# A change to a kernel

A Trainium2 kernel in Tile for eight cores. Each change is traced through the code before it is run; then its result is given, and at the end why.

## The inputs

From the reference program:

~~~python
kernel_name = 'mk_cond_seq_d1_seqx_r2_4a9d24'
~~~

The reference program's inputs, by name, type and shape, before any split over the cores:

~~~text
x: bfloat16 [2, 2048, 512]
cond_1024: bfloat16 [2, 512]
L0_cond_w_scale: bfloat16 [512, 512]
L0_cond_w_offset: bfloat16 [512, 512]
L0_cond_wq: bfloat16 [512, 512]
L0_cond_wk: bfloat16 [512, 512]
L0_cond_wv: bfloat16 [512, 512]
L0_cond_wo: bfloat16 [512, 512]
L0_cond_mlp_ln_scale: bfloat16 [512]
L0_cond_w1: bfloat16 [512, 2048]
L0_cond_w2: bfloat16 [2048, 512]
~~~

## The kernel

This version passes the check below. Parts that the changes do not touch are left out, as marked.

~~~python
import numpy as np
from concourse import mybir
import concourse.bass as bass
AF = mybir.ActivationFunctionType
OP = mybir.AluOpType
AX = mybir.AxisListType
f32 = mybir.dt.float32
bf16 = mybir.dt.bfloat16
f16 = mybir.dt.float16
L, D, NH, KD, MLP = 2048, 512, 16, 32, 2048
NT = L // 128
NCH = 4
SC = float(1.0 / np.sqrt(512.0))
SHIFT = 70.0
VS = 2.0 ** -10
EPS = 1e-5
GROUPS = [list(range(8))]
LAG = 3
PAIRS = {1, 3, 5, 7, 9, 11, 24, 37} | {32 * c + d for c in (1, 2) for d in (8, 15, 18, 21, 24, 27, 29, 31, 33)} | {96 + d for d in (8, 15, 19, 23, 27)}
LAST = ((0, 256), (256, 384), (384, 512))
LO, HI = 2.0 ** -112, 1e34
def input_shard_spec():
    return {}
def _rope_tables():
    inv = (10000.0 ** (-np.arange(0, KD, 2, dtype=np.float32) / KD)).astype(np.float32)
    ang = np.arange(L, dtype=np.float32)[:, None] * inv[None, :]
    c, s = np.cos(ang), np.sin(ang)
    cos = np.tile(np.repeat(c, 2, axis=1).T, (4, 1))
    sin = np.tile(np.stack([-s, s], axis=2).reshape(L, KD).T, (4, 1))
    tab = np.stack([cos, sin], axis=1).astype(np.float16)
    return np.ascontiguousarray(tab.reshape(128, 2, NCH, 512).transpose(2, 0, 1, 3))
def _exact_path(tc, ins, out, rope_dram, ident_dram, mask_dram):
    nc = tc.nc
# ... lines 34 to 39 left out
    ):
        ident = cp.tile([128, 128], f16, name="xident")
        nc.sync.dma_start(ident[:], ident_dram[:, :])
        identb = cp.tile([128, 128], bf16, name="xidentb")
        nc.vector.tensor_copy(identb[:], ident[:])
        mask = cp.tile([128, 4], f32, name="xmask")
        nc.sync.dma_start(mask[:], mask_dram[:, :])
        nhalf = cp.tile([128, 1], f32, name="xnhalf")
        nc.vector.memset(nhalf[:], -0.5)
        lnw = cp.tile([128, 4], bf16, name="xlnw")
        nc.sync.dma_start(lnw[:], ins["L0_cond_mlp_ln_scale"][:].rearrange("(k p) -> p k", p=128))
        hT = cp.tile([128, 4, L], f16, name="xhT")
        qk = [cp.tile([128, 4, L], f16, name=f"xqk{m}") for m in range(2)]
        Vx = cp.tile([128, NT, 512], bf16, name="xV")
        qm = cp.tile([128, L], f16, name="xqm")
        yall = hT[:].rearrange("p k l -> p (k l)").rearrange("p (t c) -> p t c", c=512)
        def stats(xin):
            st = wp.tile([128, 6], f32, name="xst", tag="xst")
            nc.vector.bn_stats(st[:], xin)
            mv = wp.tile([128, 2], f32, name="xmv", tag="xmv")
            nc.vector.bn_aggr(mv[:], st[:])
            ve = wp.tile([128, 1], f32, name="xve", tag="xve")
            nc.vector.tensor_scalar(ve[:], mv[:, 1:2], EPS, None, OP.add)
            rs = wp.tile([128, 1], f32, name="xrs", tag="xrs")
            nc.gpsimd.tensor_tensor(rs[:], ve[:], nhalf[:], OP.pow)
            return mv, rs
        def transposed(src, idt, dt, dst):
            tp = pp.tile([128, 4, 128], dt, name="xtp", tag="xb", bufs=2)
            for k in range(4):
                nc.tensor.transpose(tp[:, k, :], src[:, 128 * k:128 * k + 128], idt[:])
            nc.vector.tensor_copy(dst, tp[:])
        with tc.For_i(0, 2) as bb:
            xb = x[bass.ds(bb, 1), :, :].rearrange("o l d -> (o l) d")
            condT = wp.tile([128, 4], bf16, name="xcond", tag="xcond")
            nc.sync.dma_start(condT[:], cond[bass.ds(bb, 1), :].rearrange("o (k p) -> p (o k)", p=128))
            mods = []
            for nm in ("L0_cond_w_scale", "L0_cond_w_offset"):
                w = wp.tile([128, 4, 512], bf16, name="xwm", tag="xwm")
                nc.sync.dma_start(w[:], wv3(nm))
                ps = pp.tile([128, 512], f32, name="xps", tag="xa", bufs=2)
                cb_ = wp.tile([128, 4, 128], bf16, name="xcb", tag="xcb")
                nc.vector.tensor_copy(cb_[:], condT[:].unsqueeze(2).to_broadcast([128, 4, 128]))
                for k in range(4):
                    nc.tensor.matmul(ps[:], cb_[:, k, :], w[:, k, :], start=(k == 0), stop=(k == 3))
                md = wp.tile([128, 512], f32, name="xmd", tag=f"xmd{len(mods)}", bufs=1)
                nc.vector.tensor_copy(md[:], ps[:])
                mods.append(md)
            with tc.For_i(0, NT) as t:
                xt = wp.tile([128, 512], bf16, name="xxt", tag="xxt")
                nc.sync.dma_start(xt[:], xb[bass.ds(t * 128, 128), :])
                mv, rs = stats(xt[:])
                h = wp.tile([128, 512], f32, name="xh", tag="xh")
                nc.vector.tensor_scalar(h[:], xt[:], mv[:, 0:1], rs[:], OP.subtract, OP.mult)
                nc.vector.tensor_tensor(h[:], h[:], mods[0][:], OP.mult)
                h16 = wp.tile([128, 512], f16, name="xh16", tag="xh16")
                nc.vector.tensor_tensor(h16[:], h[:], mods[1][:], OP.add)
                transposed(h16, ident, f16, hT[:, :, bass.ds(t * 128, 128)])
            for m, nm in enumerate(("L0_cond_wq", "L0_cond_wk")):
                w = wp.tile([128, 4, 512], bf16, name="xwm", tag="xwm")
                nc.sync.dma_start(w[:], wv3(nm))
                wB = wp.tile([128, 4, 512], bf16, name="xwB", tag="xwB", bufs=1)
# ... lines 101 to 103 left out
                with tc.For_i(0, NCH) as j:
                    rp = wp.tile([128, 2, 512], f16, name="xrp", tag="xrp")
                    nc.sync.dma_start(rp[:], rope_dram[bass.ds(j, 1), :, :, :].rearrange("o p a f -> (o p) a f"))
                    for cb in range(4):
                        ts = []
                        for i, ww in enumerate((w, wB)):
                            ps = pp.tile([128, 512], f32, name="xps", tag="xa", bufs=2)
                            for k in range(4):
                                nc.tensor.matmul(ps[:], ww[:, k, 128 * cb:128 * cb + 128], hT[:, k, bass.ds(j * 512, 512)], start=(k == 0), stop=(k == 3))
                            tt = wp.tile([128, 512], f32, name="xtt", tag=f"xtt{i}")
                            nc.vector.tensor_tensor(tt[:], ps[:], rp[:, i, :], OP.mult)
                            ts.append(tt)
                        nc.vector.tensor_tensor(qk[m][:, cb, bass.ds(j * 512, 512)], ts[0][:], ts[1][:], OP.add)
            w = wp.tile([128, 4, 512], bf16, name="xwm", tag="xwm")
            nc.sync.dma_start(w[:], wv3("L0_cond_wv"))
            with tc.For_i(0, NT) as t:
                ps = pp.tile([128, 512], f32, name="xps", tag="xa", bufs=2)
                for k in range(4):
                    nc.tensor.matmul(ps[:], hT[:, k, bass.ds(t * 128, 128)], w[:, k, :], start=(k == 0), stop=(k == 3))
                nc.vector.tensor_copy(Vx[:, bass.ds(t, 1), :].rearrange("p o c -> p (o c)"), ps[:])
            with tc.For_i(0, 4) as cb:
                with tc.For_i(0, 4) as hh:
                    mk = wp.tile([128, 1], f32, name="xmk", tag="xmk")
                    nc.vector.tensor_copy(mk[:], mask[:, bass.ds(hh, 1)])
                    nc.vector.tensor_scalar(qm[:], qk[0][:, bass.ds(cb, 1), :].rearrange("p o l -> p (o l)"), mk[:], None, OP.mult)
                    with tc.For_i(0, NT) as qt:
                        S = pp.tile([128, L], f32, name="xS", tag="xS", bufs=1)
                        for j in range(4):
                            nc.tensor.matmul(S[:, 512 * j:512 * j + 512], qm[:, bass.ds(qt * 128, 128)],
                                             qk[1][:, bass.ds(cb, 1), 512 * j:512 * j + 512].rearrange("p o l -> p (o l)"), start=True, stop=True)
                        mx = wp.tile([128, 1], f32, name="xmx", tag="xmx")
                        nc.vector.reduce_max(mx[:], S[:], axis=AX.X)
                        nm_ = wp.tile([128, 1], f32, name="xnm", tag="xnm")
                        nc.vector.tensor_scalar(nm_[:], mx[:], -SC, None, OP.mult)
                        P = wp.tile([128, L], bf16, name="xP", tag="xP")
                        sm = wp.tile([128, 1], f32, name="xsm", tag="xsm")
                        nc.scalar.activation(P[:], S[:], AF.Exp, bias=nm_[:], scale=SC, accum_out=sm[:])
                        PT = wp.tile([128, 16, 128], bf16, name="xPT", tag="xPT")
                        for q4 in range(4):
                            transposed(P[:, 512 * q4:512 * q4 + 512], identb, bf16, PT[:, 4 * q4:4 * q4 + 4, :])
                        yp = pp.tile([128, 512], f32, name="xps", tag="xa", bufs=2)
                        for kt in range(NT):
                            nc.tensor.matmul(yp[:, 0:32], PT[:, kt, :], Vx[:, kt, bass.ds(cb * 128 + hh * 32, 32)], start=(kt == 0), stop=(kt == NT - 1))
                        rc = wp.tile([128, 1], f32, name="xrc", tag="xrc")
                        nc.vector.reciprocal(rc[:], sm[:])
                        nc.vector.tensor_scalar(yall[:, bass.ds(qt, 1), bass.ds(cb * 128 + hh * 32, 32)].rearrange("p o c -> p (o c)"),
                                                yp[:, 0:32], rc[:], None, OP.mult)
            wo = wp.tile([128, 4, 512], bf16, name="xwm", tag="xwm")
            nc.sync.dma_start(wo[:], wv3("L0_cond_wo"))
            w1 = cp.tile([128, 4, MLP], bf16, name="xw1")
            nc.sync.dma_start(w1[:], wv3("L0_cond_w1"))
            w2 = cp.tile([128, 16, 512], bf16, name="xw2")
            nc.sync.dma_start(w2[:], wv3("L0_cond_w2"))
            with tc.For_i(0, NT) as t:
                xt = wp.tile([128, 512], bf16, name="xxt", tag="xxt")
                nc.sync.dma_start(xt[:], xb[bass.ds(t * 128, 128), :])
                yT = wp.tile([128, 4, 128], f16, name="xyT", tag="xyT")
                transposed(yall[:, bass.ds(t, 1), :].rearrange("p o c -> p (o c)"), ident, f16, yT[:])
                ps = pp.tile([128, 512], f32, name="xps", tag="xa", bufs=2)
                for k in range(4):
                    nc.tensor.matmul(ps[:], yT[:, k, :], wo[:, k, :], start=(k == 0), stop=(k == 3))
                x1 = wp.tile([128, 512], f32, name="xx1", tag="xx1")
                nc.vector.tensor_tensor(x1[:], ps[:], xt[:], OP.add)
                mv, rs = stats(x1[:])
                h16 = wp.tile([128, 512], f16, name="xh16", tag="xh16")
                nc.vector.tensor_scalar(h16[:], x1[:], mv[:, 0:1], rs[:], OP.subtract, OP.mult)
                h2T = wp.tile([128, 4, 128], f16, name="xh2T", tag="xh2T")
                transposed(h16, ident, f16, h2T[:])
                nc.vector.tensor_tensor(h2T[:], h2T[:], lnw[:].unsqueeze(2).to_broadcast([128, 4, 128]), OP.mult)
                H = pp.tile([128, L], f32, name="xS", tag="xS", bufs=1)
                for m in range(16):
                    for k in range(4):
                        nc.tensor.matmul(H[:, 128 * m:128 * m + 128], w1[:, k, 128 * m:128 * m + 128], h2T[:, k, :], start=(k == 0), stop=(k == 3))
                G = wp.tile([128, 16, 128], f16, name="xG", tag="xG")
                nc.scalar.activation(G[:].rearrange("p a b -> p (a b)"), H[:], AF.Gelu_apprx_tanh)
                ps = pp.tile([128, 512], f32, name="xps", tag="xa", bufs=2)
                for m in range(16):
                    nc.tensor.matmul(ps[:], G[:, m, :], w2[:, m, :], start=(m == 0), stop=(m == 15))
                ot = wp.tile([128, 512], bf16, name="xot", tag="xot")
                nc.vector.tensor_tensor(ot[:], ps[:], x1[:], OP.add)
                nc.sync.dma_start(out[bass.ds(bb, 1), bass.ds(t * 128, 128), :].rearrange("o t d -> (o t) d"), ot[:])
def kernel(tc, ins, outs):
# ... lines 186 to 194 left out
    with tc.sbuf_pool(name="flagp", bufs=1) as fp:
        bad = fp.tile([1, 1], mybir.dt.int32, name="bad")
# ... lines 197 to 200 left out
def _fast_path(tc, ins, out, rope_dram, ident_dram, pid, b, g, bad):
# ... lines 202 to 207 left out
    ):
        ident = cp.tile([128, 128], f16, name="ident")
        condT = cp.tile([128, 4], bf16, name="condT")
        wsc = cp.tile([128, 4, 512], bf16, name="wsc")
        wof = cp.tile([128, 4, 512], bf16, name="wof")
        wraw = cp.tile([128, 4, 3, 128], bf16, name="wraw")
        wpB = cp.tile([128, 4, 2, 128], bf16, name="wpB")
        WA = cp.tile([128, 4, 2, 128], f16, name="WA")
        WP = [cp.tile([128, 4, 2, 128], f16, name=f"WP{h}") for h in range(2)]
        WV = cp.tile([128, 4, 128], f16, name="WV")
        xT0 = cp.tile([128, 8, 1, 4, 64], f16, name="xT0")
        xT13 = cp.tile([128, 3, 4, 8, 64], f16, name="xT13")
        xT = [[xT0[:, :, 0, k, :] for k in range(4)]] + [[xT13[:, j, k, :, :] for k in range(4)] for j in range(3)]
        rope = [cp.tile([128, 2, 512], f16, name=f"rope{j}") for j in range(4)]
        qT = [cp.tile([128, 2, 512], f16, name=f"qT{j}") for j in range(4)]
        kT = [cp.tile([128, 2, 512], f16, name=f"kT{j}") for j in range(4)]
        V = [[cp.tile([128, 4, 2, 33], bf16, name=f"V{j}{p}") for p in range(2)] for j in range(4)]
        wo = cp.tile([128, 4, 512], bf16, name="wo")
        w1 = cp.tile([128, 4, MLP], bf16, name="w1")
        w2 = cp.tile([128, 16, 512], bf16, name="w2")
        lnw = cp.tile([128, 4], bf16, name="lnw")
        xres0 = cp.tile([128, 512], bf16, name="xres0")
        xres13 = cp.tile([128, 3, 512], bf16, name="xres13")
        xres = [xres0[:]] + [xres13[:, j, :] for j in range(3)]
        nhalf = cp.tile([128, 4], f32, name="nhalf")
        sane = cp.tile([128, 8], f32, name="sane")
        ones = cp.tile([128, 1], f16, name="ones")
        mpad = [cp.tile([128, 2, 4, 128], f16, name=f"mpad{j}") for j in range(2)]
        mx = cp.tile([128, NCH, 2, 4, 2], f32, name="mx")
        xo = x[:, :, :].rearrange("b (c r t) d -> b c (r t) d", c=NCH, r=8)
        wr = lambda nm: ins[nm][:, bass.ds(g * 128, 128)].rearrange("(k p) c -> p k c", p=128)
        state = {}
        def open_exchange(*dsts):
            cm = tc.collective(replica_groups=GROUPS, shared_outs=list(dsts), sems=len(dsts))
            state["cm"] = [cm, cm.__enter__(), list(dsts), 0]
        def run_exchange(out_ap, in_ap, **kw):
            cm, cc, dsts, n = state["cm"]
            inc = cc.remote_dma_broadcast_einops(out_ap, in_ap, remote_sem=cc.sems[n], **kw)
            cc.wait_inc(cc.sems[n], inc, acquire=[dsts[n]])
            state["cm"][3] += 1
            if n == len(dsts) - 1:
                cm.__exit__(None, None, None)
        ET = mybir.EngineType
# ... lines 251 to 264 left out
        def loads_late():
            nc.sync.dma_start(rope[0][:], rope_dram[0])
            nc.sync.dma_start(wraw[:, :, 2, :], wr("L0_cond_wv"))
            for j in range(1, 4):
                nc.sync.dma_start(rope[j][:], rope_dram[j])
        w2v = ins["L0_cond_w2"][:, :].rearrange("(k p) c -> p k c", p=128)
        def load_wo():
            nc.sync.dma_start(lnw[:], ins["L0_cond_mlp_ln_scale"][:].rearrange("(k p) -> p k", p=128))
            nc.sync.dma_start(wo[:], ins["L0_cond_wo"][:, :].rearrange("(k p) c -> p k c", p=128))
        def load_w1(k):
            nc.sync.dma_start(w1[:, k, :], ins["L0_cond_w1"][128 * k:128 * k + 128, :])
        def load_w2(k):
            nc.sync.dma_start(w2[:, 4 * k:4 * k + 4, :], w2v[:, 4 * k:4 * k + 4, :])
# ... lines 278 to 284 left out
        warm = wp.tile([128, 128], f16, name="warm", tag="warm", bufs=1)
# ... lines 286 to 289 left out
        def swap_pairs(m):
            for h in range(2):
                nc.gpsimd.tensor_copy(wpB[:, :, m, :].rearrange("p k (i h) -> p k i h", h=2)[:, :, :, h],
                                      wraw[:, :, m, :].rearrange("p k (i h) -> p k i h", h=2)[:, :, :, 1 - h])
        def ln_stats(xin):
            st = wp.tile([128, 6], f32, name="st", tag="st", bufs=4)
            nc.vector.bn_stats(st[:], xin)
            mv = wp.tile([128, 2], f32, name="mv", tag="mv", bufs=4)
            nc.vector.bn_aggr(mv[:], st[:])
            ve = wp.tile([128, 1], f32, name="ve", tag="ve", bufs=4)
            nc.vector.tensor_scalar(ve[:], mv[:, 1:2], EPS, None, OP.add)
            rs = wp.tile([128, 1], f32, name="rs", tag="rs", bufs=4)
            nc.gpsimd.tensor_tensor(rs[:], ve[:], nhalf[:, 0:1], OP.pow)
            return mv, rs
        def ln_apply(xin, h2, mv, rs):
            nc.vector.tensor_scalar(h2, xin, mv[:, 0:1], rs[:], OP.subtract, OP.mult)
        def share_norm(c, mvrs):
            xh = wp.tile([128, 512], f16, name="xh", tag="xh", bufs=4)
            ln_apply(xres[c], xh[:], *mvrs)
            return xh
        def send_tile(n):
            return wp.tile([128, 4, 2, n, 4, 64], f16, name="send", tag=f"send{n}", bufs=1)
        def share_tr(xh, bb, tp):
            for k in range(4):
                nc.tensor.transpose(tp[:, k, :], xh[64 * bb:64 * bb + 64, 128 * k:128 * k + 128], ident[64 * bb:64 * bb + 64, 64 * bb:64 * bb + 64])
        def share_one(send, i, xh, bb, cpy):
            tp = pp.tile([128, 4, 64], f16, name="tp", tag="S", bufs=3)
            share_tr(xh, bb, tp)
            cpy(send[:, :, bb, i, :, :], tp[:].unsqueeze(1).to_broadcast([128, 4, 4, 64]))
        def share_both(send, i, xh, cpy):
            tp = pp.tile([128, 2, 4, 4, 64], f16, name="tp", tag="S", bufs=3)
            for bb in range(2):
                share_tr(xh, bb, tp[:, bb, 0, :, :])
            cpy(send[:, :, :, i, :, :].rearrange("p d b k t -> p b d (k t)"),
                tp[:, :, 0, :, :].rearrange("p b k t -> p b (k t)").unsqueeze(2).to_broadcast([128, 2, 4, 256]))
        def share_trigger(i, dst, send):
            if i == 0:
                return xcc.remote_dma_broadcast_einops(dst[:].rearrange("p r c k t -> p r (c k t)"), send[:].rearrange("p d b c k t -> p (d b) (c k t)"),
                                                       remote_sem=xcc.sems[i], rearrange="R p S f -> S p R f")
            return xcc.remote_dma_broadcast_einops(dst[:].rearrange("p c k r t -> p (c k) r t"), send[:].rearrange("p d b c k t -> p (d b) (c k) t"),
                                                   remote_sem=xcc.sems[i], rearrange="R p S q t -> S p q R t")
        def proj_mm(m, j, w, dst):
            for k in range(4):
                nc.tensor.matmul(dst, w[:, k, m, :], xT[j][k], start=(k == 0), stop=(k == 3))
        def rtiles():
            t1 = wp.tile([128, 512], f16, name="t1", tag="t1", bufs=3)
            t2 = wp.tile([128, 512], f16, name="t2", tag="t2", bufs=3)
            return t1, t2
        def rope_half(m, j, h, src, dst):
            nc.vector.scalar_tensor_tensor(dst[:], src, cc_[:, 2 * h + m:2 * h + m + 1], rope[j][:, h, :], OP.add, OP.mult)
        def pad_add(eng, dst, t1, t2, p):
            for jj in range(2):
                h = 2 * p + jj
                eng.tensor_tensor(dst[64 * jj:64 * jj + 32, p, :], t1[32 * h:32 * h + 32, :], t2[32 * h:32 * h + 32, :], OP.add)
        def pad_dma(eng, dst, t1, t2):
            r = wp.tile([128, 512], f16, name="rr", tag="rr", bufs=2)
            eng.tensor_tensor(r[:], t1[:], t2[:], OP.add)
            for h in range(4):
                nc.sync.dma_start(dst[64 * (h % 2):64 * (h % 2) + 32, h // 2, :], r[32 * h:32 * h + 32, :])
        def vproj(j, p, tag="m", bufs=1):
            vp = pp.tile([128, 4, 2, 32], f32, name="vp", tag=tag, bufs=bufs)
# ... lines 351 to 361 left out
        wps = pp.tile([128, 128], f32, name="wps", tag="m", bufs=1)
        def dummy(n):
            for i in range(n):
                nc.tensor.matmul(wps[:], warm[:], warm[:], start=True, stop=True)
# ... lines 366 to 380 left out
        mv3 = wp.tile([128, 3, 2], f32, name="mv3", tag="mv3", bufs=1)
        sts = []
        for j in range(1, 4):
            st = wp.tile([128, 6], f32, name="st", tag="st", bufs=4)
# ... lines 385 to 388 left out
        ve3 = wp.tile([128, 3], f32, name="ve3", tag="ve3", bufs=1)
        nc.vector.tensor_scalar(ve3[:], mv3[:, :, 1], EPS, None, OP.add)
        rs3 = wp.tile([128, 3], f32, name="rs3", tag="rs3", bufs=1)
        nc.gpsimd.tensor_tensor(rs3[:], ve3[:], nhalf[:, 0:3], OP.pow)
        dummy(34)
        modp = pp.tile([128, 8], f32, name="modp", tag="acc", bufs=1)
# ... lines 395 to 399 left out
        scl = cp.tile([128, 4], f32, name="scl")
        nc.vector.tensor_copy(scl[:], modp[:, 0:4])
        def scale_pairs(h, ks=range(4)):
            for k in ks:
                nc.vector.tensor_scalar(WP[h][:, k, :, :].rearrange("q p (m c) -> q m p c", m=2),
                                        (wraw[:, k, 0:2, :], wpB[:, k, :, :])[h].rearrange("q m (p c) -> q m p c", p=2), scl[:, k:k + 1], None, OP.mult)
        scale_pairs(0)
        xh = []
        for j in range(1, 4):
            t = wp.tile([128, 512], f16, name="xh", tag="xh", bufs=4)
            ln_apply(xres[j], t[:], mv3[:, j - 1, :], rs3[:, j - 1:j])
            xh.append(t)
        share_both(snd13, 0, xh[0], act_cp)
        modo = pp.tile([128, 8], f32, name="modo", tag="acc", bufs=1)
# ... lines 414 to 417 left out
        ofs = cp.tile([128, 4], f16, name="ofs")
        nc.vector.tensor_copy(ofs[:], modo[:, 0:4])
        scale_pairs(1, (0, 1))
        cps = pp.tile([128, 8], f32, name="cps", tag="acc", bufs=1)
# ... lines 422 to 424 left out
        cc_ = cp.tile([128, 8], f32, name="cc")
# ... lines 426 to 430 left out
        tp2 = pp.tile([128, 2, 4, 4, 64], f16, name="tp", tag="S", bufs=3)
        for bb in range(2):
            share_tr(xh[1], bb, tp2[:, bb, 0, :, :])
        dve_cp(snd13[:, :, :, 1, :, :].rearrange("p d b k t -> p b d (k t)"),
               tp2[:, :, 0, :, :].rearrange("p b k t -> p b (k t)").unsqueeze(2).to_broadcast([128, 2, 4, 256]))
        share_both(snd13, 2, xh[2], act_cp)
        inc13 = share_trigger(1, xT13, snd13)
        def scale_rest(ms, ks=range(4)):
            for m in ms:
                for k in ks:
                    nc.gpsimd.tensor_scalar(WV[:, k, :] if m == 2 else WA[:, k, m, :], wraw[:, k, m, :], scl[:, k:k + 1], None, OP.mult)
        scale_rest((2,), (0, 1))
        xcc.wait_inc(xcc.sems[0], inc0, acquire=[xT0[:]])
        dummy(6)
        def pair_mm(S, p, h):
            for k in range(4):
                nc.tensor.matmul(S, WP[h][:, k, p, :], xT[0][k], start=(k == 0), stop=(k == 3))
        def pair_pad(p, t1, t2):
            for m in range(2):
                for jj in range(2):
                    src_ = slice(64 * m + 32 * jj, 64 * m + 32 * jj + 32)
                    eng = nc.gpsimd if p == 0 and m == 0 and jj == 0 else nc.vector
                    eng.tensor_tensor((qT, kT)[m][0][64 * jj:64 * jj + 32, p, :], t1[src_, :], t2[src_, :], OP.add)
        SA = pp.tile([128, 512], f32, name="SA", tag="acc", bufs=1)
        SB = pp.tile([128, 2, 512], f32, name="S", tag="S", bufs=3)
        pair_mm(SA[:], 0, 0)
        pair_mm(SB[:, 0, :], 0, 1)
        t1, t2 = rtiles()
        nc.vector.scalar_tensor_tensor(t1[:], SA[:], cc_[:, 4:5], rope[0][:, 0, :], OP.add, OP.mult)
        nc.vector.scalar_tensor_tensor(t2[:], SB[:, 0, :], cc_[:, 5:6], rope[0][:, 1, :], OP.add, OP.mult)
        pair_pad(0, t1, t2)
        scale_rest((2,), (2, 3))
        scale_rest((1, 0))
        def submax(c, p, t):
            qs = slice(128 * t, 128 * t + 128)
            S = pp.tile([128, 2, 512], f32, name="S", tag="S", bufs=3)
            for h in range(2):
                nc.tensor.matmul(S[:, h, :], qT[c][64 * h:64 * h + 64, p, qs], kT[0][64 * h:64 * h + 64, p, :], start=True, stop=True)
            nc.vector.reduce_max(mx[:, c, p, t, :], S[:], axis=AX.X)
        def max_col(c, p):
            nc.vector.tensor_scalar(mpad[c % 2][:, p, :, 32::64], mx[:, c, p, :, :], -1.0, -SHIFT / SC, OP.mult, OP.add)
        def max_add(c, p, tag="m"):
            tq = pp.tile([128, 4, 128], f16, name="tq", tag=tag, bufs=3 if tag == "S" else 1)
            for t in range(4):
                nc.tensor.transpose(tq[:, t, :], mpad[c % 2][:, p, t, :], ident[:])
            nc.vector.tensor_tensor(qT[c][:, p, :], qT[c][:, p, :], tq[:].rearrange("p a b -> p (a b)"), OP.add)
        dummy(30)
        submax(0, 0, 0)
        submax(0, 0, 1)
        vp0 = vproj(0, 0, "acc", 1)
        nc.scalar.activation(V[0][0][:, :, :, 0:32], vp0[:], AF.Copy, scale=VS)
        submax(0, 0, 2)
        xcc.wait_inc(xcc.sems[1], inc13, acquire=[xT13[:]])
        xcm.__exit__(None, None, None)
        recv0 = wp.tile([128, 8, 64], f16, name="recv", tag="recv", bufs=2)
        state["recv", 0] = recv0
        open_exchange(recv0[:])
        def swap_dma(qa):
            qb = wp.tile([128, 512], f16, name="qb", tag="qb", bufs=2)
            for h in range(2):
                nc.sync.dma_start(qb[:].rearrange("(i h) f -> h i f", h=2)[h], qa[:].rearrange("(i h) f -> h i f", h=2)[1 - h])
            return qb
        A1 = pp.tile([128, 512], f32, name="A", tag="m", bufs=1)
        proj_mm(1, 1, WA, A1[:])
        k1a = wp.tile([128, 512], f16, name="qa", tag="qa", bufs=2)
# ... lines 496 to 498 left out
        p1 = [wp.tile([128, 512], f16, name="p1", tag=t, bufs=2) for t in ("ra", "rb")]
        p1t = rtiles()
        def pair1(h):
            S1 = pp.tile([128, 2, 512], f32, name="S", tag="S", bufs=3)
            pair_mm(S1[:, 0, :], 1, h)
            nc.scalar.activation(p1[h][:], S1[:, 0, :], AF.Identity, bias=cc_[:, 6 + h:7 + h])
            nc.gpsimd.tensor_tensor(p1t[h][:], p1[h][:], rope[0][:, h, :], OP.mult)
        pair1(0)
        max_col(0, 0)
        max_add(0, 0, "acc")
        def k_mm(j):
            A = pp.tile([128, 512], f32, name="A", tag="m", bufs=1)
            B = pp.tile([128, 512], f32, name="B", tag="m", bufs=1)
            proj_mm(1, j, WA, A[:])
            proj_mm(1, j, WB, B[:])
            ra, rb = rope_evac(1, A[:], B[:])
            t1, t2 = rtiles()
            nc.gpsimd.tensor_tensor(t1[:], ra[:], rope[j][:, 0, :], OP.mult)
            nc.gpsimd.tensor_tensor(t2[:], rb[:], rope[j][:, 1, :], OP.mult)
            pad_dma(nc.gpsimd, kT[j], t1, t2)
        def v_part(j, p):
            vp = vproj(j, p)
            nc.vector.tensor_scalar(V[j][p][:, :, :, 0:32], vp[:], VS, None, OP.mult)
        def q_half(c, h, m=0):
            if h == 0:
                state["qA", c] = pp.tile([128, 512], f32, name="A", tag="m", bufs=1)
            A = state["qA", c]
            for k in (2 * h, 2 * h + 1):
                nc.tensor.matmul(A[:], WA[:, k, m, :], xT[c][k], start=(k == 0), stop=(k == 3))
            if h == 0:
                return
            qa = wp.tile([128, 512], f16, name="qa", tag="qa", bufs=2)
            nc.vector.tensor_scalar(qa[:], A[:], cc_[:, m:m + 1], None, OP.add)
            state["qk"[m], c] = (qa, swap_dma(qa))
        def q_rope(c):
            qa, qb = state["q", c]
            t1, t2 = rtiles()
            nc.vector.tensor_tensor(t1[:], qa[:], rope[c][:, 0, :], OP.mult)
            nc.vector.tensor_tensor(t2[:], qb[:], rope[c][:, 1, :], OP.mult)
            pad_dma(nc.vector, qT[c], t1, t2)
        def k_rope(j):
            qa, qb = state["k", j]
            t1, t2 = rtiles()
            nc.vector.tensor_tensor(t1[:], qa[:], rope[j][:, 0, :], OP.mult)
            nc.vector.tensor_tensor(t2[:], qb[:], rope[j][:, 1, :], OP.mult)
            pad_add(nc.vector, kT[j], t1, t2, 0)
            pad_add(nc.gpsimd, kT[j], t1, t2, 1)
        steps = [(c, p, kt) for c in range(NCH) for p in range(2) for kt in range(NT)]
        hooks = [[] for _ in range(len(steps) + 1)]
        def at(i, fn, *a):
            hooks[i].append((fn, a))
        def pv(i):
            c, p, kt = steps[i]
            P = state.pop(("P", i))
            if kt == 0:
                state["acc"] = pp.tile([128, 4, 2, 33], f32, name="acc", tag="acc", bufs=1)
            acc = state["acc"]
            for qt in range(4):
                for h in range(2):
                    nc.tensor.matmul(acc[:, qt, h, :], P[:, h, 128 * qt:128 * qt + 128], V[kt // 4][p][:, kt % 4, h, :],
                                     start=(kt == 0 and qt == 0 and h == 0), stop=(kt == NT - 1), skip_group_check=True)
            if kt == NT - 1:
                finish_pair(c, p, acc)
        def finish_pair(c, p, acc):
            if p == 0:
                state["yb"] = wp.tile([128, 4, 128], f16, name="yb", tag="yb", bufs=2)
            yb = state["yb"]
            a0 = wp.tile([128, 8, 33], f32, name="a0", tag="a0", bufs=2)
            nc.vector.tensor_copy(a0[:], acc[:].rearrange("p a b c -> p (a b) c"))
            rc = wp.tile([128, 8], f32, name="rc", tag="rc", bufs=2)
            nc.vector.reciprocal(rc[:], a0[:, :, 32])
            nc.vector.tensor_tensor(yb[:, :, 64 * p:64 * p + 64].rearrange("p a (b c) -> p a b c", c=32),
                                    a0[:, :, 0:32].rearrange("p (a b) c -> p a b c", b=2),
                                    rc[:].rearrange("p (a b) -> p a b", b=2).unsqueeze(3).to_broadcast([128, 4, 2, 32]), OP.mult)
            nc.vector.scalar_tensor_tensor(sane[:], a0[:, :, 32], LO, sane[:], OP.is_ge, OP.mult)
            nc.vector.scalar_tensor_tensor(sane[:], a0[:, :, 32], HI, sane[:], OP.is_le, OP.mult)
        def exchange(c):
            yb = state["yb"]
            ty = pp.tile([128, 4, 128], f16, name="ty", tag="acc" if c == NCH - 1 else "m", bufs=1)
            for qt in range(4):
                nc.tensor.transpose(ty[:, qt, :], yb[:, qt, :], ident[:])
            ys = wp.tile([128, 8, 64], f16, name="ys", tag="ys", bufs=2)
            nc.vector.tensor_scalar(ys[:], ty[:].rearrange("p a (h b) -> p (a h) b", b=64), cv[:], None, OP.add)
            run_exchange(state["recv", c][:], ys[:], rearrange="R p S f -> S p R f")
            if c == 0:
                open_pair(0)
        def m_wo(c, gs=range(4)):
            recv = state["recv", c]
            if 0 in gs:
                state["xp", c] = pp.tile([128, 512], f32, name="xp", tag="m", bufs=1)
            xp = state["xp", c]
            for gg in gs:
                nc.tensor.matmul(xp[:], recv[:, 2 * gg:2 * gg + 2, :], wo[:, gg, :], start=(gg == 0), stop=(gg == 3))
            if 3 not in gs:
                return
            x1 = wp.tile([128, 512], f32, name="x1", tag="x1", bufs=2)
            nc.vector.tensor_tensor(x1[:], xp[:], xres[c], OP.add)
            state["x1", c] = x1
            state["ln", c] = ln_stats(x1[:])
        def m_ln(c):
            h2 = wp.tile([128, 512], f16, name="h2", tag="h2", bufs=2)
            ln_apply(state["x1", c][:], h2[:], *state["ln", c])
            state["h2", c] = h2
        def m_tr(c):
            h2 = state["h2", c]
            th = pp.tile([128, 4, 128], f16, name="th", tag="m", bufs=1)
            for k in range(4):
                nc.tensor.transpose(th[:, k, :], h2[:, 128 * k:128 * k + 128], ident[:])
            hT = wp.tile([128, 4, 128], f16, name="hT", tag="hT", bufs=2)
            nc.vector.tensor_tensor(hT[:], th[:], lnw[:].unsqueeze(2).to_broadcast([128, 4, 128]), OP.mult)
            state["hT", c] = hT
            state["G", c] = wp.tile([128, 16, 128], f16, name="G", tag="G", bufs=2)
        def m_w1(c, m4, ms, last=False):
            hT = state["hT", c]
            if 0 in ms:
                state["hp", c, m4] = pp.tile([128, 512], f32, name="hp", tag="S" if last else "m", bufs=3 if last else 1)
            hp = state["hp", c, m4]
            for mm in ms:
                m = 4 * m4 + mm
                for k in range(4):
                    nc.tensor.matmul(hp[:, 128 * mm:128 * mm + 128], w1[:, k, 128 * m:128 * m + 128], hT[:, k, :],
                                     start=(k == 0), stop=(k == 3))
            if 3 not in ms:
                return
            if last:
                nc.scalar.activation(state["G", c][:, 4 * m4:4 * m4 + 4, :].rearrange("p a b -> p (a b)"), hp[:], AF.Gelu_apprx_tanh)
                return
            hb = wp.tile([128, 512], f16, name="hb", tag="hb", bufs=3)
            nc.vector.tensor_copy(hb[:], hp[:])
            sq = wp.tile([128, 512], f16, name="sq", tag="sq", bufs=2)
            eng = nc.gpsimd
            eng.tensor_tensor(sq[:], hb[:], hb[:], OP.mult)
            eng.tensor_scalar(sq[:], sq[:], 0.044715, 1.0, OP.mult, OP.add)
            eng.tensor_tensor(sq[:], sq[:], hb[:], OP.mult)
            state["hb", c, m4] = (hb, sq)
        def m_gelu(c, m4, part=2):
            hb, sq = state["hb", c, m4]
            if part != 1:
                nc.scalar.activation(sq[:], sq[:], AF.Tanh, scale=float(np.sqrt(2.0 / np.pi)))
            if part == 0:
                return
            nc.vector.scalar_tensor_tensor(state["G", c][:, 4 * m4:4 * m4 + 4, :].rearrange("p a b -> p (a b)"), sq[:], 1.0, hb[:], OP.add, OP.mult)
        def m_w2(c, m8):
            if m8 == 0:
                state["op", c] = pp.tile([128, 512], f32, name="op", tag="m", bufs=1)
            op = state["op", c]
            for m in range(2 * m8, 2 * m8 + 2):
                nc.tensor.matmul(op[:], state["G", c][:, m, :], w2[:, m, :], start=(m == 0), stop=(m == 15))
        def m_out(c):
            ot = wp.tile([128, 512], bf16, name="ot", tag="ot", bufs=2)
            nc.vector.scalar_tensor_tensor(ot[:], state["op", c][:], 0.5, state["x1", c][:], OP.mult, OP.add)
            state["ot", c] = ot
        def m_gather(c):
            run_exchange(state["every", c][:], state["ot", c][:], repeat="R p f -> S p R f")
            open_pair(c + 1)
        def open_pair(c):
            if c < NCH - 1:
                state["every", c] = wp.tile([128, 8, 512], bf16, name="every", tag="every", bufs=2)
                state["recv", c + 1] = wp.tile([128, 8, 64], f16, name="recv", tag="recv", bufs=2)
                open_exchange(state["recv", c + 1][:], state["every", c][:])
            else:
                fl = wp.tile([128, 2, 8, 264], bf16, name="every", tag="every", bufs=2)
                state["halves"] = fl
                state["every", c] = [fl[:, lo // 256, :, lo % 256:lo % 256 + hi - lo + 8 * (lo == 0)] for lo, hi in LAST]
                open_exchange(*state["every", c])
        def m_store(c):
            every = state["every", c]
            for bb in range(2):
                nc.sync.dma_start(out[bb, 512 * c:512 * c + 512, :].rearrange("(r t) d -> t r d", r=8), every[64 * bb:64 * bb + 64, :, :])
        def check_rows():
            low = wp.tile([128, 1], f32, name="low", tag="low", bufs=1)
            nc.vector.tensor_reduce(low[:], state["halves"][:, 0, :, 256:264], AX.XY, OP.min)
            off = wp.tile([128, 1], f16, name="off", tag="off", bufs=1)
            nc.vector.tensor_scalar(off[:], low[:], -1.0, 1.0, OP.mult, OP.add)
            fps = pp.tile([1, 8], f32, name="fps", tag="acc", bufs=1)
            nc.tensor.matmul(fps[:, 0:1], off[:], ones[:], start=True, stop=True)
            nc.vector.tensor_copy(bad[:], fps[:, 0:1])
        def m_last(c):
            for i, (lo, hi) in enumerate(LAST):
                cs = slice(lo, hi)
                op = pp.tile([128, hi - lo], f32, name="opl", tag="S", bufs=3)
                for m in range(16):
                    nc.tensor.matmul(op[:], state["G", c][:, m, :], w2[:, m, cs], start=(m == 0), stop=(m == 15))
                ot = wp.tile([128, hi - lo + 8 * (lo == 0)], bf16, name="otl", tag=f"otl{i}", bufs=1)
                if lo == 0:
                    nc.vector.tensor_copy(ot[:, 256:264], sane[:])
                nc.vector.tensor_tensor(ot[:, 0:hi - lo], op[:], state["x1", c][:, cs], OP.add)
                every = state["every", c][i]
                run_exchange(every, ot[:], repeat="R p f -> S p R f")
# ... lines 688 to 692 left out
                                                       state["halves"][64 * bb:64 * bb + 64, h, :, 0:256])
        def tail_wo(c):
            recv = state["recv", c]
            for gg in range(4):
                nc.tensor.matmul(xpl[:], recv[:, 2 * gg:2 * gg + 2, :], wo[:, gg, :], start=False, stop=(gg == 3), skip_group_check=True)
            state["ln", c] = ln_stats(xpl[:])
            x1 = wp.tile([128, 512], f32, name="x1", tag="x1", bufs=2)
            nc.scalar.copy(x1[:], xpl[:])
            state["x1", c] = x1
            h2 = wp.tile([128, 512], f16, name="h2", tag="h2", bufs=2)
            ln_apply(x1[:], h2[:], *state["ln", c])
            state["h2", c] = h2
        def tail_tr(c):
            h2 = state["h2", c]
            hT = wp.tile([128, 4, 128], f16, name="hT", tag="hT", bufs=2)
            ths = [pp.tile([128, 2, 128], f16, name="thl", tag=t, bufs=n) for t, n in (("acc", 1), ("S", 3))]
            for k in range(4):
                nc.tensor.transpose(ths[k // 2][:, k % 2, :], h2[:, 128 * k:128 * k + 128], ident[:])
            nc.vector.tensor_tensor(hT[:, 0:2, :], ths[0][:], lnw[:, 0:2].unsqueeze(2).to_broadcast([128, 2, 128]), OP.mult)
            for k in (2, 3):
                nc.scalar.activation(hT[:, k, :], ths[1][:, k - 2, :], AF.Copy, scale=lnf[:, k:k + 1])
            state["hT", c] = hT
            state["G", c] = wp.tile([128, 16, 128], f16, name="G", tag="G", bufs=2)
        def vbias():
            cvp = pp.tile([128, 8], f32, name="cvp", tag="m", bufs=1)
            for k in range(4):
                nc.tensor.matmul(cvp[:, 0:1], wraw[:, k, 2, :], ofs[:, k:k + 1], start=(k == 0), stop=(k == 3))
            nc.vector.tensor_copy(cv[:], cvp[:, 0:1])
        def pad1():
            pair_pad(1, *p1t)
        cv = cp.tile([128, 1], f32, name="cv")
        lnf = cp.tile([128, 4], f32, name="lnf")
        order.__exit__(None, None, None)
        order = tc.manual_schedule(engines={ET.PE, ET.Activation, ET.DVE, ET.SP})
        order.__enter__()
# ... lines 728 to 743 left out
        at(16, vbias)
        at(60, lambda: nc.vector.tensor_copy(lnf[:], lnw[:]))
        at(26, load_wo)
        for k in range(4):
            at(28 + 3 * k, load_w1, k)
            at(44 + 3 * k, load_w2, k)
        subs = [((0, 1), (5, 7, 9, 11), 11, 14), ((1, 0), (20, 22, 24, 26), 26, 28)]
        for c in range(1, NCH):
            o = 32 * c
            ts = (o, o + 1, o + 5, o + 7) if c == 1 else (o + 3, o + 5, o + 6, o + 7)
            subs.append(((c, 1), ts, ts[3], o + 11))
            if c < NCH - 1:
                subs.append(((c + 1, 0), (o + 13, o + 17, o + 20, o + 23), o + 23, o + 26))
        for c, o, r in ((1, 9, 16), (2, 24, 28), (3, 37, 46)):
            at(o, q_half, c, 0)
            at(o + 1, q_half, c, 1)
            at(r, q_rope, c)
        for (c, p), ts, tc_, ta in subs:
            for t in range(4):
                at(ts[t], submax, c, p, t)
            at(tc_, max_col, c, p)
            at(ta, max_add, c, p, "S" if ta % 32 == 26 else "m")
        for c in range(1, NCH):
            o = 32 * c
# ... lines 768 to 771 left out
            at(o + 13, m_tr, c - 1)
            w = 4 if c == NCH - 1 else 3
            for m4 in range(4):
                at(o + 15 + w * m4, m_w1, c - 1, m4, (0, 1))
                at(o + 16 + w * m4, m_w1, c - 1, m4, (2, 3))
                at(o + min(21 + w * m4, 31), m_gelu, c - 1, m4, 0 if c == NCH - 1 and m4 == 3 else 2)
        for c in range(1, NCH):
            o = 32 * c
            last = c == NCH - 1
            if last:
                at(o + 29, m_w2, c - 1, 0)
# ... lines 783 to 790 left out
        def qk(i):
            c, p, kt = steps[i]
            S = pp.tile([128, 2, 512], f32, name="S", tag="S", bufs=3)
            for h in range(2):
                nc.tensor.matmul(S[:, h, :], kT[kt // 4][64 * h:64 * h + 64, p, 128 * (kt % 4):128 * (kt % 4) + 128],
                                 qT[c][64 * h:64 * h + 64, p, :], start=True, stop=True)
            P = wp.tile([128, 2, 512], bf16, name="P", tag="P", bufs=5)
            nc.scalar.activation(P[:], S[:], AF.Exp, scale=SC)
            state["P", i] = P
        def pv_due(i):
            j = i - LAG
            if j < 0 or (j % NT == 0 and j > 0):
                return []
            return [j - 1, j] if j % NT == 1 and j > NT else [j]
        i = 0
        while i < len(steps):
            group = (i, i + 1) if i in PAIRS else (i,)
            for n in group:
                qk(n)
            side = [h for n in group for h in hooks[n]]
            rows = (submax, max_col) if len(group) == 2 else ()
            for n in group:
                for j in pv_due(n):
# ... lines 814 to 821 left out
        for i in range(len(steps) - LAG, len(steps)):
            pv(i)
        wtail = pp.tile([128, 512], f32, name="wtail", tag="S", bufs=3)
        xpl = pp.tile([128, 512], f32, name="xpl", tag="S", bufs=3)
        def warm_pe(n):
            for i in range(n):
                nc.tensor.matmul(wtail[:], warm[:], w2[:, 0, :], start=True, stop=True)
        c = NCH - 1
        nc.tensor.matmul(xpl[:], ident[:], xres[c], start=True, stop=False, skip_group_check=True)
        junk = wp.tile([128, 1], f32, name="junk", tag="junk", bufs=1)
        nc.scalar.activation(junk[:], scl[:, 0:1], AF.Gelu_apprx_tanh)
        m_w2(c - 1, 2)
        m_w2(c - 1, 3)
        exchange(c)
        m_gelu(c - 1, 3, 1)
        for m8 in range(4, 8):
            m_w2(c - 1, m8)
        m_out(c - 1)
# ... lines 840 to 843 left out
        tail_tr(c)
        for m4 in range(4):
            m_w1(c, m4, (0, 1, 2, 3), last=True)
        m_last(c)
        check_rows()
        order.__exit__(None, None, None)
~~~

## The check

Each version is built for the chip and then run in the instruction-level simulator with its race detector on. The run must end, and the outputs must be finite and agree with the reference within bounds. A version can fail by a data race, a semaphore race, a deadlock, NaN or inf, wrong values, a read of memory that it has not written, or a refusal by the build. The simulator fills memory that was never written with NaN and refuses most reads of bytes that still belong to an earlier tile. Tile gives a tile its slot at its first write; tiles of one tag take their slots in the order in which the code first writes them, while other ready work may be reordered; a deadlock over slots is found when the kernel is built.

## Change 1, to the kernel above

~~~diff
--- before.py
+++ after.py
@@ -16,7 +16,7 @@
 EPS = 1e-5
 GROUPS = [list(range(8))]
 LAG = 3
-PAIRS = {1, 3, 5, 7, 9, 11, 24, 37} | {32 * c + d for c in (1, 2) for d in (8, 15, 18, 21, 24, 27, 29, 31, 33)} | {96 + d for d in (8, 15, 19, 23, 27)}
+PAIRS = {1, 3, 5, 7, 9, 11, 28, 37} | {32 * c + d for c in (1, 2) for d in (8, 15, 18, 21, 24, 27, 29, 31, 33)} | {96 + d for d in (8, 15, 19, 23, 27)}
 LAST = ((0, 256), (256, 384), (384, 512))
 LO, HI = 2.0 ** -112, 1e34
 def input_shard_spec():
@@ -747,14 +747,14 @@
         for k in range(4):
             at(28 + 3 * k, load_w1, k)
             at(44 + 3 * k, load_w2, k)
-        subs = [((0, 1), (5, 7, 9, 11), 11, 14), ((1, 0), (20, 22, 24, 26), 26, 28)]
+        subs = [((0, 1), (3, 5, 7, 9), 9, 13), ((1, 0), (19, 21, 23, 25), 25, 28)]
         for c in range(1, NCH):
             o = 32 * c
             ts = (o, o + 1, o + 5, o + 7) if c == 1 else (o + 3, o + 5, o + 6, o + 7)
             subs.append(((c, 1), ts, ts[3], o + 11))
             if c < NCH - 1:
                 subs.append(((c + 1, 0), (o + 13, o + 17, o + 20, o + 23), o + 23, o + 26))
-        for c, o, r in ((1, 9, 16), (2, 24, 28), (3, 37, 46)):
+        for c, o, r in ((1, 9, 16), (2, 28, 34), (3, 37, 46)):
             at(o, q_half, c, 0)
             at(o + 1, q_half, c, 1)
             at(r, q_rope, c)
~~~

### Trace

1. The hunks.
- `PAIRS`: 24 becomes 28, so steps 28 and 29 form a group and 24, 25 run singly. This touches the order of `qk` (tags "S", "P") against hooks.
- `subs`: for (0,1), `submax` moves to 3, 5, 7, 9, `max_col` to 9, `max_add` to 13. For (1,0), `submax` moves to 19, 21, 23, 25, `max_col` to 25, and `max_add` stays at 28. This touches `qT[0]`, `qT[1]`, `kT[0]`, `mx`, `mpad`, tags "S" and "m".
- q projection of chunk 2: `q_half` moves from 24, 25 to 28, 29, `q_rope` from 28 to 34. This touches tags "m", "qa", "qb", "t1", "t2", "rr" and `qT[2]`.
No shape, pool size or engine changes.

2. Lines 728 to 743, 768 to 771, 783 to 790 and 814 to 821 are left out; they hold further hooks and the hook dispatch. Nothing is assumed of them.

3. Is `qT[0][:, 1, :]` written before `submax(0, 1, 0)` at step 3? It reads `qT[c][64 * h:64 * h + 64, p, qs]` and `kT[0][..., p, :]` with p = 1. The writer is `pad1`, through `pair_pad(1, *p1t)`, and no printed `at` registers it. The first read moves two steps earlier, so this stays open. The rest of the chain holds: `max_col` at 9 is registered after `submax` t = 3 at 9, `max_add` is at 13, and the first `qk` of (0,1) is step 16.

4. Is `qT[1]` ready for `submax(1, 0, 0)` at 19? `q_rope(1)` at 16 fills it through `pad_dma`, three steps ahead. `max_col(1, 0)` writes `mpad[1][:, 0]` at 25, `max_add` reads it at 28, and `qk` of chunk 1 starts at 32. Program order is correct.

5. Is `qT[2]` ready? `q_rope(2)` is at 34. For c = 1, o = 32, the first `submax(2, 0)` is at o + 13 = 45. The gap is eleven steps.

6. Tags "qa" and "qb", two slots each. `q_half(2, 1)` at 29 allocates one of each and `q_rope(2)` frees them at 34. `q_half(3, 1)` at 38 takes the next. Among printed hooks only one pair is live at a time, and the two slots suffice.

7. Tag "m" has `bufs=1`, so only one tile of it can be live. `q_half` keeps one across two hooks: `if h == 0: state["qA", c] = pp.tile([128, 512], f32, name="A", tag="m", bufs=1)`, with matmuls k = 0, 1 (`start=(k == 0)`) at h = 0 and k = 2, 3 at h = 1. Its only reader, `nc.vector.tensor_scalar(qa[:], A[:], ...)`, comes after k = 3. Does another "m" tile get written between the halves?

8. Hook lists by registration order. The `q_half` loop is registered before the `subs` loop.
- `hooks[28]`: `load_w1(0)`, `q_half(2, 0)`, then `max_add(1, 0, tag)` with `"S" if ta % 32 == 26 else "m"`; 28 % 32 = 28, so the tag is "m".
- `hooks[29]`: `q_half(2, 1)`.
`side = [h for n in group for h in hooks[n]]` for group (28, 29) gives `load_w1(0)`, `q_half(2, 0)`, `max_add(1, 0, "m")`, `q_half(2, 1)`. The printed `rows = (submax, max_col)` singles out neither function.

9. The other windows for comparison. Chunk 1, steps 9 and 10: `submax` uses "S" and `max_col` uses no PSUM. Chunk 3, steps 37 and 38: `submax(1, 1)` at 37 uses "S". The old window 24, 25 held only `submax`. `max_add(0, 1)` at 13 follows the release of A at 10 and precedes `vbias` at 16. Only the window at 28, 29 encloses an "m" allocation.

10. Following step 8. A is first written by matmul k = 0 and takes the one slot. `max_add` allocates `tq = pp.tile([128, 4, 128], f16, name="tq", tag=tag, bufs=... 1)`, and its first `nc.tensor.transpose(tq[:, t, :], ...)` needs that slot. The slot frees only after matmuls k = 2, 3 and the `tensor_scalar` reading A. Tile may ordinarily move ready work past a blocked instruction, but here `order = tc.manual_schedule(engines={ET.PE, ET.Activation, ET.DVE, ET.SP})` holds those engines to the written order. On PE the order is k = 0, 1, four transposes, k = 2, 3. The Trainium skill, "TensorE: Matmul & The Clock Gate", states that matmuls start and end in program order and that a transpose is a matmul. On DVE the `tensor_tensor` reading `tq` also precedes the `tensor_scalar` that frees A. The cycle is: transpose waits on the slot, the slot on k = 3, and k = 3 on the transpose.

11. Forecast. The cycle of step 10 follows from printed lines on every schedule that keeps the manual order, and a slot deadlock shows at build time, before any simulated read. The early read in step 3 is only possible and would be met later. A deadlock on tag "m" is expected.

Verdict before the run: it deadlocks (chance of passing: 10 in 100).

### Result

The version deadlocked.

~~~text
concourse.bass_interp.DeadlockException: Deadlock detected!
Tile tq_1247 (needed by I-1248, InstMatmult from kernel.py::475) is waiting for a slot of tag 'm' of pool 'psum' (bufs=1); all of that tag's slots are held by A_1244.
If the tiles on a line above must be live at the same time, raise bufs= for their tag or give some of them another tag.
Core 0, ins I-1249, InstMatmult from kernel.py::475 deadlocked waiting for instruction I-1248, InstMatmult from kernel.py::475 to start in instruction I-1249
Core 0, ins I-1250, InstMatmult from kernel.py::475 deadlocked waiting for instruction I-1248, InstMatmult from kernel.py::475 to start in instruction I-1250
Core 0, ins I-1252, InstTensorTensor from kernel.py::476 deadlocked waiting for instruction I-1251, InstMatmult from kernel.py::475 to complete in instruction I-1252
Core 0, ins I-1252, InstTensorTensor from kernel.py::476 deadlocked waiting for instruction I-1248, InstMatmult from kernel.py::475 to complete in instruction I-1252
Core 0, ins I-1252, InstTensorTensor from kernel.py::476 deadlocked waiting for instruction I-1249, Inst
~~~

## Trying a fix

Step 10 found this fault: `tq_1247` is the tile of `max_add(1, 0, "m")`, and `A_1244` is that of `q_half(2, 0)`. One repair is to let `q_half(2, 1)` free A before `max_add`; making the halves adjacent also keeps out any unprinted hook at 29.

~~~diff
--- before.py
+++ after.py
@@ -757,5 +757,5 @@
         for c, o, r in ((1, 9, 16), (2, 28, 34), (3, 37, 46)):
             at(o, q_half, c, 0)
-            at(o + 1, q_half, c, 1)
+            at(o + (c != 2), q_half, c, 1)
             at(r, q_rope, c)
         for (c, p), ts, tc_, ta in subs:
~~~

For chunk 2 both halves now sit at 28, registered before `max_add`, so A is read and freed before `tq` is written. The projection stays in group (28, 29), `q_rope(2)` stays at 34, and no tile is added. The remaining risk is the early `submax(0, 1, 0)` at 3: the hook of `pad1` is not printed, and if it comes later, scores would be read too soon. That weighs moderately. Chance of passing: 70 in 100.

The patched version passed the check.

The run confirms that, with both halves at 28, `A` frees the slot before `tq`; the patched version was not run on a chip. The patch cures the fault. It gives up the second half's place at 29; the rest of the change stays. That the adjacent halves keep out other hooks guesses at the left-out dispatch. On the printed lines, `max_add` at 29, registered after `q_half(2, 1)`, would also avoid the overlap.

## Why change 1 failed

The PSUM tag "m" has `bufs=1`, so its tiles cannot be live together; this rule comes from the code and the message. An "m" tile first written between another's first write and its last use has to wait for that last use. The wait never ends when, as here, a use still to come stands behind the waiting write in the written order of an engine.

The original kernel has the same `max_add` at 28, but `A` lived over steps 24 and 25 and was already released.

On a chip. The build stops while the instructions are being ordered, so no program exists and nothing reaches a chip.

The trace in hindsight. Steps 7, 8 and 10 decided it, and they hold. Steps 8 and 10 took it that the left-out dispatch runs `side` in list order, although step 2 says that nothing is assumed of those lines. Step 10 inferred the meaning of `manual_schedule` from its name. The message agrees with both. Step 9's "Only the window at 28, 29" covers printed hooks alone. Step 11's "follows from printed lines" claims too much, since the cycle also rests on the left-out dispatch and on what `manual_schedule` does.

Step 3's doubt did not show as a fault in the check: the patched version keeps `(3, 5, 7, 9), 9, 13` and passed. The hook of `pad1` stays unprinted, so the order itself cannot be read from the page. The (1, 0) reads from step 19, judged in step 4, are kept too and passed with it.

To carry over. When hook indices move in a manually scheduled loop, list for each tag the span from a tile's first write to its last use, especially for tiles held across two hooks. Where more spans of a tag overlap than it has `bufs`, check that no use which must free a slot stands behind the write that waits for that slot, in an engine's written order or through the data it needs.
